# A change to a kernel

A Trainium2 kernel in raw Bass. Each change is traced through the code before it is run; then its result is given, and at the end why.

## The inputs

From the reference program:

~~~python
kernel_name = 'mk_adaln_ffn_d2_seqx_r8_ae1ce8'
~~~

The reference program's inputs, by name, type and shape:

~~~text
x: float32 [64, 32, 512]
cond_128: float32 [64, 128]
fside_S_0: float32 [32]
L0_cond_W0: float32 [128, 128]
L0_cond_b0: float32 [128]
L0_cond_W1: float32 [128, 128]
L0_cond_b1: float32 [128]
L0_cond_W2: float32 [128, 8]
L0_cond_b2: float32 [8]
L0_cond_weight: float32 [8, 32, 32, 1]
L0_cond_bias_k: float32 [8, 32]
L0_ffn_gate_q: int32 [1376, 512]
L0_ffn_gate_scale: float32 [1376]
L0_ffn_gate_A: float32 [512, 32]
L0_ffn_gate_B: float32 [32, 1376]
L0_ffn_up_q: int32 [1376, 512]
L0_ffn_up_scale: float32 [1376]
L0_ffn_up_A: float32 [512, 32]
L0_ffn_up_B: float32 [32, 1376]
L0_ffn_down_q: int32 [512, 1376]
L0_ffn_down_scale: float32 [512]
L0_ffn_down_A: float32 [1376, 32]
L0_ffn_down_B: float32 [32, 512]
L1_cond_weight: float32 [32, 8, 9]
L1_cond_c_weight: float32 [32, 128]
L1_ffn_weight: float32 [512, 512]
~~~

## The kernel

This version passes the check below. Parts that the changes do not touch are left out, as marked.

~~~python
from contextlib import ExitStack
from concourse import mybir
F32 = mybir.dt.float32
F32R = mybir.dt.float32r
BF16 = mybir.dt.bfloat16
I32 = mybir.dt.int32
ACT = mybir.ActivationFunctionType
ALU = mybir.AluOpType
AX_X = mybir.AxisListType.X
AX_XY = mybir.AxisListType.XY
P = 128
B, S, H = 64, 32, 512
TOKENS = B * S
I = 1376
R = 32
EXPERTS = 8
TAPS, PAD = 9, 4
CONV_GROUPS = 4
Q_ZERO, Q_STEP, LR_SCALE = 7.5, 0.005, 0.02
FP8_MAX, AMAX_MIN = 448.0, 1e-12
HC = H // P
HALF = H // 2
IC = -(-I // P)
GROUPS = TOKENS // P
GB = P // S
TILE = 512
TILES = TOKENS // TILE
TG = TILE // P
PHASES = 16
PLACES = H // PHASES
EDGE = 2 * PAD
CG = S // CONV_GROUPS
PAIRS = CONV_GROUPS // 2
STEPS = ((4, 6, 6),) + ((8, 8),) * (TILES - 2) + ((8, 6, 2),)
RING = 8
# ... lines 36 to 43 stand in the diff
LATE = GROUPS - TG
ACCUMULATED = (0, 1, 2, 3)
FUSED = (4, 5, 6, 8, 9, 12, 13)
# ... lines 47 to 55 left out
LAST_BANKS = (3, 5)
LAST_COLUMNS = TILE // 2
W_SPREAD = 5
# ... lines 59 to 71 stand in the diff
          lr_a, lr_b, down_q, down_s, down_a, down_b, conv_w, ctx_w, fside, ffn_w,
          batch_mask, ident_in, turned, edges, ffn_turned, bias_row, lr_b_rows, out):
    with ExitStack() as ctx:
        def sb(name, shape, dt, stack=ctx):
            return stack.enter_context(nc.sbuf_tensor(name, shape, dt))
        def sem(name):
            return ctx.enter_context(nc.semaphore(name))
        ps = ctx.enter_context(nc.psum_tensor("ps", [P, 8, 512], F32))
# ... lines 80 to 85 left out
        mix_kept = sb("mix_kept", [P, H], F32)
        diag = sb("diag", [P, P], F32)
        ident = sb("ident", [P, P], F32)
# ... lines 89 to 97 left out
        lr_a_w = sb("lr_a_w", [P, HC, 2, 2, R], F32R)
        down_sb = sb("down_sb", [P, H], F32)
        agg_b = sb("agg_b", [P, TOKENS], F32)
        mix = sb("mix", [P, GROUPS, P], F32)
# ... lines 102 to 106 left out
        s_sum = sb("s_sum", [P, 2, R], F32)
        ident_r = sb("ident_r", [P, P], F32R)
        t4d = sb("t4d", [P, TILE], F32R)
        phase1 = ExitStack()
        gate_w = sb("gate_w", [P, HC * I], F32R, phase1)
        up_w = sb("up_w", [P, HC * I], F32R, phase1)
        h_hi = sb("h_hi", [P, IC, TILE], F32R, phase1)
# ... lines 114 to 132 stand in the diff
        att_bias = sb("att_bias", [P, TILE // S, S], F32, early)
        pad_small = sb("pad_small", [P, SPARE], F32, early)
        stage_lr_a = sb("stage_lr_a", [P, HC, 2, R], F32, early)
# ... lines 136 to 142 stand in the diff
        lr_b_parts = sb("lr_b_parts", [P, 2, 2, LRC], F32R, early)
        warm_ones = sb("warm_ones", [P, TILE], BF16, early)
        pad_lr = sb("pad_lr", [P, 2 * I + H - 6 * LRC - TILE // 2], F32, early)
# ... lines 146 to 154 stand in the diff
        t16 = sb("t16", [P, TILES, PHASES, P], BF16, phase2)
        m16 = sb("m16", [P, 2, 2 * H], BF16, phase2)
        v_plus = sb("v_plus", [P, 2, 2 * H], F32, phase2)
# ... lines 158 to 160 left out
        def plain(ap):
            return ap.bitcast(F32)
# ... lines 163 to 201 left out
        logit_mm = sem("logit_mm")
        soft = sem("soft")
        exp_done = sem("exp_done")
# ... lines 205 to 212 stand in the diff
        aggb_mm, aggb_ready = sem("aggb_mm"), sem("aggb_ready")
        row_mm, row_ready, row_stored, row_in = sem("row_mm"), sem("row_ready"), sem("row_stored"), sem("row_in")
        ctx_mm, ctx_sum = sem("ctx_mm"), sem("ctx_sum")
# ... lines 216 to 218 left out
        lra_hi, lra_ready = sem("lra_hi"), sem("lra_ready")
# ... lines 220 to 328 left out
        def part_rows(p, m, v):
            return p[(2 * m + v) * R:(2 * m + v + 1) * R]
        def out_rows(g):
# ... lines 332 to 341 stand in the diff
            rows = x_nat[:, g, :].rearrange("p (k n) -> p k n", n=PLACES)
            engine.dma_start(turned[t].rearrange("p (k g n) -> p k g n", g=TG, n=PLACES)[:, :, gi, :],
                             rows).then_inc(done, 16)
            edge = edges[t].rearrange("p (k g n) -> p k g n", g=TG, n=PLACES)[:, :, gi, :]
            for at, into, of in ((0, 1, 0), (PAD, 0, 1)):
                engine.dma_start(edge[:, at:at + PAD, into:into + PLACES - 1],
                                 rows[:, at:at + PAD, of:of + PLACES - 1]).then_inc(done, 16)
        block = ctx.enter_context(nc.Block())
        @block.sync
        def _(sp):
            sp.dma_start(cond_in_sb[:], cond_pack).then_inc(cond_in, 16)
            sp.dma_start(cond_w_sb[:], cond_w).then_inc(mixw_in, 16)
            sp.dma_start(cond_w_left[:], cond_w_rest).then_inc(mixw_in, 16)
            sp.dma_start(ident[:], ident_in).then_inc(ident_loaded, 16)
            sp.dma_start(bias_k_sb[:], bias_k).then_inc(bias_k_in, 16)
            sp.dma_start(stage_lr_b[:].rearrange("p m n -> p (m n)"), lr_b).then_inc(lrb_in, 16)
            sp.dma_start(x_nat[:, 0:TG, :], x_tile(x, 0)).then_inc(x_in[0], 16)
            sp.dma_start(stage_lr_a[:].rearrange("p c m r -> p (c m r)"), lr_a).then_inc(lr_in, 16)
# ... lines 360 to 372 left out
            sp.dma_start(lr_b_rows.rearrange("m v r (c n) -> (r c) m v n", n=LRC),
                         plain(lr_b_parts[:])).then_inc(lrb_stored, 16)
# ... lines 375 to 393 left out
            for t in range(TILES):
                sp.dma_start(edges[t].rearrange("p (k q) -> p k q", q=P),
                             zeros[:].unsqueeze(1).to_broadcast([P, EDGE, P])).then_inc(edge_zero, 16)
# ... lines 397 to 416 left out
            for g in range(LATE):
                if g == LATE - 1:
                    sp.wait_ge(cond_mm, TILES * HC)
# ... lines 420 to 424 left out
            sp.wait_ge(wq_step, W_STEPS * HC)
# ... lines 426 to 447 left out
        def _(pe):
            mm = nc.tensor.matmul
            def keep_clock(n):
                for _ in range(n):
                    mm(ps[:, 7, :], warm_ones[:, 0:P], warm_ones[:], start=True, stop=True)
            pe.wait_ge(const_set, 2)
            keep_clock(WARM[0])
            pe.wait_ge(cond_in, 16)
            mm(ps[:, 0, 0:B], w0_sb, cond_sb, start=True, stop=True).then_inc(h0_mm, 1)
            keep_clock(WARM[1])
            pe.wait_ge(h0_act, 1)
            mm(ps[:, 1, 0:B], w1_sb, h0[:], start=True, stop=True).then_inc(h1_mm, 1)
            keep_clock(WARM[2])
            pe.wait_ge(h1_act, 1)
            mm(ps[0:B, 2, 0:EXPERTS], h1[:], w2_sb, start=True, stop=True).then_inc(logit_mm, 1)
# ... lines 463 to 478 stand in the diff
            def condition(t):
# ... lines 480 to 487 stand in the diff
                    last.then_inc(cond_mm, 1)
            def down_turn(t, j):
# ... lines 490 to 492 left out
                mm(ps[:, 5 + 2 * (j % 2), 0:P], s4[:, n % 2, :], ident_r[:], start=True, stop=True).then_inc(turn_mm, 1)
# ... lines 494 to 505 left out
            def down(t, j):
# ... lines 507 to 512 left out
                for ic in range(IC):
# ... lines 514 to 524 left out
                    for part in (h_hi, h_lo):
                        first, end = ic == 0 and part is h_hi, ic == IC - 1 and part is h_lo
                        for m in range(2):
                            last = mm(ps[:, 4 + 2 * (j % 2) + m, 0:HALF + R], part[0:k, ic, j * P:(j + 1) * P],
                                      down_w[0:k, ic, m, :], start=first, stop=end)
                last.then_inc(down_mm, 1)
# ... lines 531 to 533 left out
            def quantised_part(t, ic, m, c, part):
# ... lines 535 to 538 left out
                last = mm(ps[0:k, bank(ic, 2 * m), :], w[:, H * ic + c * k:H * ic + (c + 1) * k], part[:, c, :],
                          start=c == 0 and part is x1_hi, stop=c == HC - 1 and part is x1_lo)
                if c == HC - 1 and part is x1_lo:
                    last.then_inc(q_mm, 1)
# ... lines 543 to 551 left out
            def spread(col, to, mm_sem):
                mm(to, amax[:, col:col + 1].to_broadcast([P, P]), ident[:], start=True, stop=True).then_inc(mm_sem, 1)
            def convolve(n):
# ... lines 555 to 563 left out
                to = ps[:, n % CONV_BANKS, :]
                for c in range(CONV_GROUPS):
                    mm(to[:, c * P:(c + 1) * P], xt[n % XT][:, c, :], conv_wt[:, c, :], start=c == 0, stop=False)
                for r in range(PAIRS):
                    last = mm(to.rearrange("p (c q) -> p c q", q=P)[:, 2 * r:2 * r + 2, 0:EDGE * CG],
# ... lines 569 to 571 left out
                if n in BIAS_ON_PE:
                    last = mm(to.rearrange("p (c f o) -> p c f o", c=CONV_GROUPS, f=PHASES),
# ... lines 574 to 577 left out
                last.then_inc(conv_mm, 1)
            def convolve_last():
# ... lines 580 to 582 left out
                for r in range(PAIRS):
                    to = last_half(r)
                    mm(to.rearrange("p (c f o) -> p c f o", c=2, f=PHASES), ctx_pick[:],
                       ctx_rhs[:, n, r * 2 * CG:(r + 1) * 2 * CG].rearrange("p (c o) -> p c o", o=CG).unsqueeze(
                           2).to_broadcast([P, 2, PHASES, CG]), start=True, stop=False)
                    for c in range(2):
                        mm(to[:, c * P:(c + 1) * P], xt[n % XT][:, 2 * r + c, :], conv_wt[:, 2 * r + c, :],
                           start=False, stop=False)
# ... lines 591 to 597 stand in the diff
                pe.wait_ge(ctx_in, 3 * 16)
                for m in range(2):
                    last = mm(ps[m * B:(m + 1) * B, 3, 0:S], cond_sb, stage_ctx_w[:], start=True, stop=True)
                last.then_inc(ctx_mm, 1)
            for t in range(TILES):
                for c in range(HC):
                    pe.wait_ge(x1_hi_ready, t * HC + c + 1)
                    if t == 0:
                        quantised_part(0, 0, 0, c, x1_hi)
                        quantised_part(0, 0, 1, c, x1_hi)
                        if c == 0:
                            pe.wait_ge(lra_ready, 1)
                        low_rank_a(c, x1_hi)
                        quantised_part(0, 1, 0, c, x1_hi)
                    pe.wait_ge(x1_lo_ready, t * HC + c + 1)
                    if t > 0:
                        low_rank_a(c, x1_hi)
                    last = low_rank_a(c, x1_lo)
                    if c == HC - 1:
                        last.then_inc(p_mm, 1)
                    if t > 0 and c == HC - 1:
                        down_turn(t - 1, TG - 1)
                    if t == 0 and c == HC - 1:
                        mm(ps[0:B, FIRST_BANK[0], 0:S], att_t[:], bias_k_sb[:], start=True, stop=True).then_inc(row_mm, 1)
# ... lines 622 to 664 left out
                            pe.wait_ge(w_steps, 1)
                        pe.wait_ge((g_ready, u_ready)[m], t * IC + ic - 1)
                        low_rank(t, ic, m)
# ... lines 668 to 675 stand in the diff
                if n == 0:
                    down_turn(TILES - 1, TG - 1)
                if n == 1:
                    down_low_rank(TILES - 1, TG - 1)
            def keep_clock_late(n):
                for _ in range(n):
                    mm(ps[:, 7, :], t16[:, 0, 0, :], flat(t16[:, 0, 0:TG, :]), start=True, stop=True)
# ... lines 683 to 690 left out
            def add_input(g):
                if g >= 8:
                    wait_evicted(pe, g - 8)
                mm(ps[:, g % 8, :], diag[:], x_nat[:, g, :], start=True, stop=False).then_inc(add_mm, 1)
# ... lines 695 to 701 left out
            for n, (t, f0, k) in enumerate(steps):
# ... lines 703 to 709 left out
                for f in range(f0, f0 + k):
                    for gi in range(TG):
                        rows = slice(gi * PLACES, (gi + 1) * PLACES)
                        last = mm(ps[:, (t * TG + gi) % 8, :], q_fp8[rows, n % BUFS, (f - f0) * P:(f - f0 + 1) * P],
                                  ffn_rows[2 * f // PHASES][rows, f % (PHASES // 2), :],
                                  start=f == 0 and not fused(t * TG + gi), stop=f == PHASES - 1)
                        if f == f0 + k - 1:
                            last.then_inc(ffn_mm, 1)
# ... lines 718 to 720 left out
        def _(act):
            copy, activation = ACT.Copy, nc.scalar.activation
# ... lines 723 to 728 left out
            activation(h0[:], ps[:, 0, 0:B], ACT.Gelu, bias=b0_sb).then_inc(h0_act, 1)
            act.wait_ge(h1_mm, 1)
            activation(h1[:], ps[:, 1, 0:B], ACT.Gelu, bias=b1_sb).then_inc(h1_act, 1)
            load_table(1, ACT.Exp)
            act.wait_ge(soft, 2)
# ... lines 734 to 747 stand in the diff
            def split_mixed(t):
                for c in range(HC):
                    split_high(t, c)
            def swap_parts(t):
                act.wait_ge(p_mm, t + 1)
                for m in range(2):
                    for v in range(2):
# ... lines 755 to 773 stand in the diff
                activation(down_b4[:], stage_down_b[:], copy).then_inc(down_hi, 1)
                activation(ident_r[:], ident[:], copy)
            def repeated_high(t):
                for m, rows in enumerate(high_rows):
                    act.wait_ge(p_sum_ready, 2 * t + m + 1)
                    activation(t4[m][rows], p_sum[rows], copy).then_inc(t4_hi_ready, 1)
            def context_high():
                act.wait_ge(ctx_sum, 1)
                activation(ctx_parts[:], y_buf[:, 0, 0:S], copy).then_inc(ctx_hi, 1)
            def convolution_high():
                act.wait_ge(conv_in, 16)
                act.wait_ge(ctx_in, 3 * 16)
                activation(ctx_pick[:], stage_mask[:, GROUPS:], copy).then_inc(ctx_ready, 1)
# ... lines 787 to 793 left out
            def keep_turned(t, j):
                n = t * TG + j
                act.wait_ge(turn_mm, n + 1)
                activation(t4d[:, j * P:(j + 1) * P], ps[:, 5 + 2 * (j % 2), 0:P], copy).then_inc(t4d_ready, 1)
            def h_high(t, ic):
# ... lines 799 to 801 left out
                activation(h_hi[0:k, ic, :], a_buf[0:k, ic % 2, :], copy).then_inc(h_hi_ready, 1)
# ... lines 803 to 807 left out
            def conv_evict(n):
                act.wait_ge(conv_mm, n + 1)
                act.wait_ge(amax_ready, n + 1)
                activation(conv_columns(n), conv_bank(n), copy).then_inc(z_act, 1)
            def conv_evict_raw(n):
                act.wait_ge(conv_mm, n + 1)
                activation(conv_columns(n), conv_bank(n), copy).then_inc(z_raw, 1)
            def conv_evict_last():
                n = GROUPS - 1
                for r in range(PAIRS):
                    act.wait_ge(conv_half, r + 1)
                    act.wait_ge(amax_ready, n + r + 1)
                    last = activation(conv_columns(n)[:, :, 2 * r:2 * r + 2, :],
                                      last_half(r).rearrange("p (c f o) -> p f c o", c=2, f=PHASES), copy)
                last.then_inc(z_act, 1)
            def unit_diagonal():
                act.wait_ge(w_steps, 6)
                activation(diag[:], ident[:], copy, scale=w_unit_inv).then_inc(diag_unit, 1)
            for t in range(TILES):
# ... lines 827 to 832 left out
                for ic in range(IC):
# ... lines 834 to 845 left out
                    activation(b_buf[0:k, ic % 2, :], ps[0:k, bank(ic, 2), :], copy,
# ... lines 847 to 851 left out
                    if ic == 1 and t == 0:
                        context_high()
                    if ic == 3 and t == 0:
# ... lines 855 to 862 stand in the diff
                            act.wait_ge(w_steps, 6)
                        else:
                            act.wait_ge(wq_step, (c - 1) * W_STEPS + 1)
                        activation(w_abs16, ffn_f[:, c * H:(c + 1) * H], ACT.Abs,
# ... lines 867 to 873 stand in the diff
                    sum_high(t, j)
                    if j == 2 and t < TILES - 1:
                        split_mixed(t + 1)
# ... lines 877 to 914 left out
            activation(out_scale, x_max, copy, scale=w_unit).then_inc(out_scale_ready, 1)
# ... lines 916 to 918 left out
            for g in range(GROUPS):
# ... lines 920 to 923 left out
                if moved_by_act(g):
# ... lines 925 to 927 left out
                    activation(x_nat[:, g, :], ps[:, g % 8, :], copy, scale=out_scale).then_inc(o_act, 1)
            wait_evicted(act, LATE + 1)
# ... lines 930 to 940 stand in the diff
            nc.gpsimd.dma_start(bias_row, row_sb).then_inc(row_stored, 16)
            for t in range(TILES):
                for ic in range(IC):
                    n = t * IC + ic
                    k = width(ic)
                    if t > 0:
                        pool.wait_ge(h_hi_ready, n + 1)
                        nc.gpsimd.tensor_tensor(h_lo[0:k, ic, :], a_buf[0:k, ic % 2, :], plain(h_hi[0:k, ic, :]),
                                                ALU.subtract).then_inc(h_lo_ready, 1)
# ... lines 950 to 955 left out
                for j in range(TG if t + 1 < TILES else TG - 1):
                    n = t * TG + j
                    pool.wait_ge(y_ready, n + 1)
                    nc.gpsimd.tensor_tensor(x_nat[:, n, :], y_buf[:, j % 2, :], x_nat[:, n, :],
                                            ALU.add).then_inc(x2_ready, 1)
            pool.wait_ge(bias_kept, 1)
            for n in BIAS_BY_POOL:
                pool.wait_ge(z_raw, counted(n, BIAS_BY_POOL))
                nc.gpsimd.tensor_tensor(conv_columns(n), conv_columns(n), slot_bias(n), ALU.add).then_inc(z_pool, 1)
            pool.wait_ge(diag_unit, 1)
            pool.wait_ge(x_steps, 2)
            nc.gpsimd.tensor_scalar(diag[:], diag[:], x_inv, None, ALU.mult).then_inc(diag_ready, 1)
            pool.wait_ge(x2_out, len(ACCUMULATED) * 16)
            for g in ACCUMULATED:
                wait_evicted(pool, g)
                nc.gpsimd.dma_start(out_rows(g), x_nat[:, g, :], accum_op=ALU.add).then_inc(out_added, 16)
        @block.vector
        def _(dve):
            v = nc.vector
            v.memset(ones[:], 1.0).then_inc(const_set, 1)
            v.memset(minus_min, -ROUND_MIN)
            for floor in (X_MAX, W_ALL - 1):
# ... lines 978 to 988 stand in the diff
            v.tensor_reduce(stat[:, 0:1], logits[:], AX_X, ALU.max, negate=True).then_inc(soft, 1)
# ... lines 990 to 1002 stand in the diff
            dve.wait_ge(att_bias_zero, 1)
# ... lines 1004 to 1015 stand in the diff
            def split_mixed(t):
                for c in range(HC):
                    dve.wait_ge(cond_mm, t * HC + c + 1)
# ... lines 1019 to 1024 stand in the diff
                split_low(t, HC - 1)
            def split_low(t, c):
                dve.wait_ge(x1_hi_ready, t * HC + c + 1)
                v.tensor_tensor(x1_lo[:, c, :], split_buf[c], plain(x1_hi[:, c, :]),
                                ALU.subtract).then_inc(x1_lo_ready, 1)
            def add_parts(t):
                for m, rows in enumerate(high_rows):
# ... lines 1032 to 1042 stand in the diff
            dve.wait_ge(row_mm, 1)
            v.tensor_copy(row_sb, ps[0:B, FIRST_BANK[0], 0:S]).then_inc(row_ready, 1)
            for n in range(4, EARLY):
                convert(n)
            dve.wait_ge(scale_in, 2 * 16)
            v.tensor_scalar(gate_sc[:], gate_sc[:], Q_STEP, None, ALU.mult).then_inc(scale_ready, 1)
            v.tensor_scalar(up_sc[:], up_sc[:], Q_STEP, None, ALU.mult).then_inc(scale_ready, 1)
            add_parts(0)
            def context_sum():
                dve.wait_ge(ctx_in, 3 * 16)
                dve.wait_ge(ctx_mm, 1)
                v.tensor_tensor(y_buf[:, 0, 0:S], ps[:, 3, 0:S], stage_side[:], ALU.add).then_inc(ctx_sum, 1)
            def context_full():
                dve.wait_ge(ctx_hi, 1)
                v.tensor_tensor(ctx_parts[B:P], y_buf[B:P, 0, 0:S], plain(ctx_parts[B:P]),
                                ALU.subtract).then_inc(ctx_low, 1)
                dve.wait_ge(ctx_low, 1)
                v.tensor_tensor(ctx_rhs[:], plain(ctx_parts[:]).unsqueeze(1).to_broadcast([P, GROUPS, S]),
                                stage_mask[:, 0:GROUPS].unsqueeze(2).to_broadcast([P, GROUPS, S]),
                                ALU.mult).then_inc(ctx_ready, 1)
# ... lines 1063 to 1067 left out
            def down_b_low():
                dve.wait_ge(down_hi, 2)
                rows = slice(2 * R, P)
                v.tensor_tensor(down_b4[rows, :], stage_down_b[rows, :], plain(down_b4[rows, :]),
                                ALU.subtract).then_inc(down_ready, 1)
            def down_scaled(t, j):
# ... lines 1074 to 1076 left out
                v.tensor_reduce(s_sum[:, n % 2, :], ps[:, x:x + 2, HALF:HALF + R].rearrange("p m r -> p r m"), AX_X,
                                ALU.add).then_inc(sum_ready, 1)
                if n >= 2:
                    dve.wait_ge(x2_ready, n - 1)
                v.tensor_tensor(y_buf[:, j % 2, :].rearrange("p (m n) -> p m n", m=2), ps[:, x:x + 2, 0:HALF],
                                down_sb[:].rearrange("p (m n) -> p m n", m=2), ALU.mult).then_inc(yq_ready, 1)
            def sum_low(t, j):
                n = t * TG + j
                dve.wait_ge(s4_hi_ready, n + 1)
                v.scalar_tensor_tensor(halves(s4, n)[:, 1], s_sum[:, n % 2, :].unsqueeze(1).to_broadcast([P, 2, R]),
                                       LR_SCALE, plain(halves(s4, n)[:, 0]), ALU.mult, ALU.subtract).then_inc(s4_ready, 1)
            def down_sum(t, j):
# ... lines 1089 to 1091 left out
                v.tensor_tensor(y_buf[:, j % 2, :], ps[:, 4 + 2 * (j % 2), :], y_buf[:, j % 2, :],
                                ALU.add).then_inc(y_ready, 1)
            def largest_of(row_mm, rows, at, largest, steps_done):
                dve.wait_ge(row_mm, rows)
                v.tensor_reduce(largest, ps[:, at, 0:rows * P], AX_X, ALU.max).then_inc(steps_done, 1)
# ... lines 1097 to 1104 left out
            def weight_largest():
                dve.wait_ge(wmax_part, HC)
                dve.wait_ge(floor_set, 2)
                v.tensor_reduce(amax[:, W_ALL:W_ALL + 1], amax[:, W_MAX:W_ALL], AX_X, ALU.max).then_inc(wmax, 1)
            def weight_scale():
                inverse_of(w_max, w_inv, w_steps)
                v.tensor_scalar(w_scale, w_inv, FP8_MAX, None, ALU.mult).then_inc(w_steps, 1)
                v.tensor_scalar(w_round, w_inv, FP8_MAX, ROUND_SCALE, ALU.mult,
                                ALU.mult).then_inc(w_steps, 1)
                v.tensor_scalar(w_unit, w_max, 1.0 / FP8_MAX, -1.0 / FP8_MAX, ALU.mult,
                                ALU.mult).then_inc(w_steps, 1)
# ... lines 1116 to 1242 left out
            def round_from(n, t, f0, k):
# ... lines 1244 to 1249 left out
                v.tensor_scalar(m16[:, n % 2, 0:k * P], flat(t16[:, t, f0:f0 + k, :]), x_round, ROUND_MIN,
                                ALU.mult, ALU.max).then_inc(m_ready, 1)
            def add_round(n, t, f0, k):
                if n in BY_ACT:
# ... lines 1254 to 1256 left out
                    v.scalar_tensor_tensor(v_plus[:, n % 2, 0:k * P], above[a % ACT_BUFS][:, 0:k * P], ROUND_MIN,
                                           scaled[a % ACT_BUFS][:, 0:k * P], ALU.add, ALU.add).then_inc(
# ... lines 1259 to 1263 left out
                v.scalar_tensor_tensor(v_plus[:, n % 2, 0:k * P], flat(t_t[:, t, f0:f0 + k, :]), x_scale,
                                       m16[:, n % 2, 0:k * P], ALU.mult, ALU.add).then_inc(v_plus_ready, 1)
            def subtract(n, t, f0, k):
# ... lines 1267 to 1270 left out
                if n in BY_ACT:
                    v.scalar_tensor_tensor(q, above[BY_ACT.index(n) % ACT_BUFS][:, 0:k * P], ROUND_MIN, v_sum,
                                           ALU.add, ALU.subtract).then_inc(q_fp8_ready, 1)
                else:
                    v.tensor_tensor(q, m16[:, n % 2, 0:k * P], v_sum, ALU.subtract).then_inc(q_fp8_ready, 1)
            def output(t):
                for g in range(t * TG, (t + 1) * TG):
                    if not moved_by_act(g):
                        dve.wait_ge(out_scale_ready, 1)
                        dve.wait_ge(ffn_mm, TG * last_step[t] + g % TG + 1)
                        v.scalar_tensor_tensor(x_nat[:, g, :], ps[:, g % 8, :], out_scale, x_nat[:, g, :],
                                               ALU.mult, ALU.add).then_inc(o_dve, 1)
# ... lines 1283 to 1294 left out
def kernel(x, cond_128, fside_S_0, L0_cond_W0, L0_cond_b0, L0_cond_W1, L0_cond_b1, L0_cond_W2, L0_cond_b2,
# ... lines 1296 to 1305 left out
    order, t_order = places[:, into_order].T.reshape(-1), places[:, of_order].T.reshape(-1)
    def chunked(w):
        w = a(w).T[order].reshape(HC, P, I)
        return np.concatenate([w[:, :, ic * P:ic * P + width(ic)].transpose(1, 0, 2).reshape(P, -1)
                               for ic in range(IC)], axis=1)
    def by_chunk(w):
        w = a(w)
        w = np.concatenate([w, np.zeros((IC * P - I,) + w.shape[1:], w.dtype)])
        return w.reshape(IC, P, -1).transpose(1, 0, 2).reshape(P, -1)
# ... lines 1315 to 1327 stand in the diff
    edge_w = np.zeros((2, CG, EDGE, PAIRS, 2, EDGE, CG), w.dtype)
    for m in range(CONV_GROUPS):
        same = slice(m * CG, (m + 1) * CG)
        for at, of in enumerate(of_order):
            for row, into in enumerate(into_order):
                if 0 <= into - of + PAD < TAPS:
                    conv_w[:, row, m, at] = w[same, :, into - of + PAD].T
                over = into - PHASES if row < PAD else into + PHASES
                if row < EDGE and 0 <= over - of + PAD < TAPS:
                    edge_w[m % 2, :, row, m // 2, m % 2, at] = w[same, :, over - of + PAD].T
    conv_w = np.concatenate([conv_w.reshape(P, CONV_GROUPS, P), edge_w.reshape(P, PAIRS, P)], axis=1)
    batch = np.arange(P)[:, None] % B
    batch_mask = np.concatenate([batch // (TG * GB) * GB + batch % GB == np.arange(GROUPS),
# ... lines 1341 to 1348 stand in the diff
        "lr_b": np.stack([a(w).reshape(P, LRC) for w in (L0_ffn_gate_B, L0_ffn_up_B)], axis=1).reshape(P, -1),
        "down_q": by_chunk(a(L0_ffn_down_q)[order].T), "down_s": broadcast(a(L0_ffn_down_scale)[order], P),
        "down_a": by_chunk(L0_ffn_down_A), "down_b": np.tile(a(L0_ffn_down_B)[:, order], (4, 1)),
        "conv_w": conv_w.reshape(P, -1), "ctx_w": a(L1_cond_c_weight).T,
        "fside": broadcast(fside_S_0, P),
        "ffn_w": a(L1_ffn_weight)[t_order][:, order].reshape(HC, P, H).transpose(1, 0, 2).reshape(P, -1),
        "batch_mask": batch_mask, "ident": np.eye(P, dtype=np.float32),
    }
    arrays = {f"in_{k}": np.ascontiguousarray(v) for k, v in arrays.items()}
# ... lines 1358 to 1371 left out
~~~

## The check

Each version is built for the chip and then run in the instruction-level simulator with its race detector on. The run must end, and the outputs must be finite and agree with the reference within bounds. A version can fail by a data race, a semaphore race, a deadlock, NaN or inf, wrong values, a read of memory that it has not written, or a refusal by the build. The simulator fills memory that was never written with NaN and refuses most reads of bytes that still belong to an earlier tile.

## Change 1, to the kernel above

~~~diff
--- before.py
+++ after.py
@@ -36,8 +36,8 @@
 BUFS = 3
 WARM = (4, 2, 2, 6, 3)
 LRC = R * I // P
-MIX_BANK, BIAS_BANK = 5, 4
-FIRST_BANK = (6, 3, 7, MIX_BANK)
+TURN_BANK, BIAS_BANK = 6, 4
+FIRST_BANK = (6, 5, 7, 3)
 EARLY = 6
 XT = 12
 CONV_BANKS = 4
@@ -59,13 +59,14 @@
 W_EACH = 3
 W_STEPS = 4
 ROUND_SCALE, ROUND_MIN = 2.0 ** 20, 1.5 * 2.0 ** 14
-COND_WIDTHS = (B, P, P, EXPERTS, 1, 1, EXPERTS, 1, 1)
+COND_WIDTHS = (B, P, P, EXPERTS, 1, 1, EXPERTS, 1, 1, 1)
 PARTS = 4
 STACKED = PARTS * EXPERTS
 SPARE = 1856
 COND_AT = tuple(sum(COND_WIDTHS[:n]) for n in range(len(COND_WIDTHS)))
 COND_COLS = sum(COND_WIDTHS)
 OB = P // S
+OC = S // OB
 def width(ic):
     return min(P, I - ic * P)
 def build(nc, x, cond_pack, cond_w, cond_w_rest, bias_k, gate_q, up_q, gate_s, up_s,
@@ -114,19 +115,20 @@
         h_lo = sb("h_lo", [P, IC, TILE], F32R, phase1)
         phase1.close()
         early = ExitStack()
-        pad_gate = sb("pad_gate", [P, 2 * HC * I - 4 * (S // OB) * P], F32, early)
-        cond_w_sb = sb("cond_w_sb", [STACKED, S // OB * P], F32, early)
-        cond_w_left = sb("cond_w_left", [STACKED, S // OB * P], F32, early)
-        cond_w_hi = sb("cond_w_hi", [STACKED, S // OB * P], F32R, early)
-        cond_w_parts = sb("cond_w_parts", [STACKED, S // OB, P], F32R, early)
+        pad_gate = sb("pad_gate", [P, 2 * HC * I - (3 + GB) * OC * S], F32, early)
+        cond_w_sb = sb("cond_w_sb", [P, OC * S], F32, early)
+        cond_w_left = sb("cond_w_left", [P, OC * S], F32, early)
+        cond_w_hi = sb("cond_w_hi", [P, OC * S], F32R, early)
+        cond_w_parts = sb("cond_w_parts", [P, OC, GB, S], F32R, early)
         cond_in_sb = sb("cond_in_sb", [P, COND_COLS], F32, early)
         h0 = sb("h0", [P, B], F32, early)
         h1 = sb("h1", [P, B], F32, early)
         logits = sb("logits", [B, EXPERTS], F32, early)
         probs = sb("probs", [B, EXPERTS], F32, early)
-        att = sb("att", [B, PARTS + PARTS // 2, EXPERTS], F32, early)
-        att_hi = sb("att_hi", [STACKED, B], F32R, early)
-        att_parts = sb("att_parts", [STACKED, B], F32R, early)
+        att = sb("att", [B, OB * PARTS, EXPERTS], F32, early)
+        att_hi = sb("att_hi", [P, B], F32R, early)
+        att_whole = sb("att_whole", [P, B], F32, early)
+        att_parts = sb("att_parts", [P, B], F32R, early)
         att_t = sb("att_t", [EXPERTS, B], F32, early)
         stat = sb("stat", [B, 6], F32, early)
         bias_k_sb = sb("bias_k_sb", [EXPERTS, S], F32, early)
@@ -136,7 +138,7 @@
         stage_mask = sb("stage_mask", [P, GROUPS + P], F32, early)
         stage_side = sb("stage_side", [P, S], F32, early)
         stage_ctx_w = sb("stage_ctx_w", [P, S], F32, early)
-        used = 4 * (COND_COLS + 2 * B + (2 + PARTS * 3 // 2) * EXPERTS + 3 * B + 6 + S + TILE + SPARE + HC * 2 * R
+        used = 4 * (COND_COLS + 2 * B + (2 + OB * PARTS) * EXPERTS + 4 * B + 6 + S + TILE + SPARE + HC * 2 * R
                     + GROUPS + P + S + S)
         pad_h = sb("pad_h", [P, (4 * IC * TILE - used) // 4 + 32], F32, early)
         stage_lr_b = sb("stage_lr_b", [P, 2, LRC], F32, early)
@@ -146,9 +148,9 @@
         stage_down_b = sb("stage_down_b", [P, H], F32, early)
         stage_down_a = sb("stage_down_a", [P, IC, R], F32, early)
         early.close()
-        cond_sb, w0_sb, w1_sb, w2_sb, b0_sb, b1_sb, b2_sb, w_sign, att_sign = (
+        cond_sb, w0_sb, w1_sb, w2_sb, b0_sb, b1_sb, b2_sb, w_sign, att_sign, att_kept = (
             cond_in_sb[0:rows, COND_AT[n]:COND_AT[n] + COND_WIDTHS[n]]
-            for n, rows in enumerate((P, P, P, P, P, P, B, STACKED, STACKED)))
+            for n, rows in enumerate((P, P, P, P, P, P, B, P, P, P)))
         phase2 = ExitStack()
         t_t = sb("t_t", [P, TILES, PHASES, P], F32, phase2)
         xt_own = sb("xt_own", [P, 2 * HC * I - HC * TOKENS], F32, phase2)
@@ -205,8 +207,9 @@
         att_tr = sem("att_tr")
         att_ready = sem("att_ready")
         mix_mm = sem("mix_mm")
-        mix_ready, mix_saved, mix_rest = sem("mix_ready"), sem("mix_saved"), sem("mix_rest")
-        att_hi_ready, att_parts_ready, att_zero = sem("att_hi_ready"), sem("att_parts_ready"), sem("att_zero")
+        mix_ready, mix_rest = sem("mix_ready"), sem("mix_rest")
+        att_whole_ready = sem("att_whole_ready")
+        att_hi_ready, att_parts_ready = sem("att_hi_ready"), sem("att_parts_ready")
         att_bias_zero = sem("att_bias_zero")
         mixw_hi, mixw_ready = sem("mixw_hi"), sem("mixw_ready")
         bias_k_in, ident_loaded = sem("bias_k_in"), sem("ident_loaded")
@@ -332,10 +335,9 @@
             return out[g * P:(g + 1) * P, :]
         def x_tile(dram, t):
             return dram[t * TILE:(t + 1) * TILE, :].rearrange("(g p) h -> p g h", p=P)
-        def mix_cells(src, q, b, g0, g1):
-            cells = src[q * S:(q + 1) * S, :].rearrange("p (o g b) -> p b g o", g=GROUPS, b=GB)[:, b, g0:g1]
-            blocks = mix[b * S:(b + 1) * S, g0:g1, b * S:(b + 1) * S].rearrange("p g (o q) -> p q g o", q=OB)[:, q]
-            return blocks, cells
+        def mix_cells(b, g0, g1):
+            cells = ps[b * S:(b + 1) * S, 0:OB, :].rearrange("p r (o g b) -> p b g o r", g=GROUPS, b=GB)[:, b, g0:g1]
+            return mix[b * S:(b + 1) * S, g0:g1, b * S:(b + 1) * S].rearrange("p g (o r) -> p g o r", r=OB), cells
         row_sb = y_buf[0:B, 0, P:P + S]
         def store(engine, g, done):
             t, gi = divmod(g, TG)
@@ -463,16 +465,19 @@
             keep_clock(WARM[3])
             pe.wait_ge(soft, 4)
             pe.wait_ge(ident_loaded, 16)
-            pe.wait_ge(att_zero, 1)
-            for at, to in ((PARTS // 2, 3), (0, 2)):
-                nc.tensor.transpose(ps[0:STACKED, to, 0:B], att[:, at:at + PARTS, :].rearrange("b n k -> b (n k)"),
-                                    ident[0:B, 0:B]).then_inc(att_tr, 1)
+            nc.tensor.transpose(ps[:, TURN_BANK, 0:B], att[:].rearrange("b n k -> b (n k)"),
+                                ident[0:B, 0:B]).then_inc(att_tr, 1)
             keep_clock(WARM[4])
             pe.wait_ge(att_parts_ready, 1)
             pe.wait_ge(mixw_ready, 1)
-            for o in range(S // OB):
-                last = mm(ps[:, MIX_BANK, o * B:(o + 1) * B], cond_w_parts[:, o, :], att_parts[:], start=True, stop=True)
-            last.then_inc(mix_mm, 1)
+            for o in range(OC):
+                for r in range(OB):
+                    rows = slice(r * STACKED, (r + 1) * STACKED)
+                    last = mm(ps[:, r, o * B:(o + 1) * B],
+                              cond_w_parts[rows, o].rearrange("k b i -> k (b i)"),
+                              att_parts[rows, :], start=True, stop=True)
+                    if o == OC - 1:
+                        last.then_inc(mix_mm, 1)
             pe.wait_ge(att_ready, 2)
             mm(ps[:, BIAS_BANK, :], ones[:], att_bias[:].rearrange("k b s -> k (b s)"),
                start=True, stop=True).then_inc(aggb_mm, 1)
@@ -480,8 +485,8 @@
                 pe.wait_ge(x_in[t], 16)
                 for c in range(HC):
                     to = FIRST_BANK[c] if t == 0 else c
-                    if to == MIX_BANK:
-                        pe.wait_ge(mix_saved, 1)
+                    if t == 0 and to == BIAS_BANK - 1:
+                        pe.wait_ge(mix_rest, GB)
                     for g in range(t * TG, (t + 1) * TG):
                         last = mm(ps[:, to, (g % TG) * P:(g % TG + 1) * P], x_nat[:, g, c * P:(c + 1) * P],
                                   mix[:, g, :], start=True, stop=True)
@@ -591,7 +596,6 @@
                     mm(to.rearrange("p (c q) -> p c q", q=P)[:, :, 0:EDGE * CG], xt[n % XT][:, CONV_GROUPS + r, :],
                        conv_wt[:, CONV_GROUPS + r, :].rearrange("p (c q) -> p c q", c=2), start=False,
                        stop=True).then_inc(conv_half, 1)
-            keep_clock(4)
             pe.wait_ge(mix_ready, 2)
             condition(0)
             def context():
@@ -668,8 +672,6 @@
                 for j in range(TG):
                     down(t, j)
                     if t + 1 < TILES and j == TG - 2:
-                        if t == 0:
-                            pe.wait_ge(mix_rest, OB * GB)
                         condition(t + 1)
             for n in range(GROUPS - 1):
                 convolve(n)
@@ -734,14 +736,15 @@
             activation(probs[:], logits[:], ACT.Exp, bias=stat[:, 0:1], accum_out=stat[:, 1:2]).then_inc(exp_done, 1)
             act.wait_ge(lrb_in, 16)
             activation(lr_b_parts[:, :, 0, :], stage_lr_b[:], copy).then_inc(lrb_hi, 1)
-            act.wait_ge(att_tr, 2)
-            activation(att_hi[:], ps[0:STACKED, 3, 0:B], copy).then_inc(att_hi_ready, 1)
-            act.wait_ge(mix_mm, 1)
+            act.wait_ge(att_tr, 1)
+            activation(att_hi[:], ps[:, TURN_BANK, 0:B], copy).then_inc(att_hi_ready, 1)
+            act.wait_ge(mix_mm, OB)
             act.wait_ge(mix_zero, 1)
-            for q in range(2, OB):
-                for b in range(GB):
-                    last = activation(*mix_cells(ps[:, MIX_BANK, :], q, b, 0, TG), copy)
+            for b in range(2, GB):
+                last = activation(*mix_cells(b, 0, TG), copy)
             last.then_inc(mix_ready, 1)
+            def spread_rest(b):
+                activation(*mix_cells(b, TG, GROUPS), copy).then_inc(mix_rest, 1)
             def split_high(t, c):
                 act.wait_ge(xs_ready, t * HC + c + 1)
                 activation(x1_hi[:, c, :], split_buf[c], copy).then_inc(x1_hi_ready, 1)
@@ -755,19 +758,15 @@
                         last = activation(part_rows(p_swap, m, v), part_rows(ps[:, bank(0, 1), :], m, 1 - v), copy,
                                           scale=LR_SCALE)
                     last.then_inc(p_swapped, 1)
+            spread_rest(2)
+            act.wait_ge(aggb_mm, 1)
+            activation(agg_b[:, 0:TILE], ps[:, BIAS_BANK, :], copy).then_inc(aggb_ready, 1)
+            spread_rest(3)
             act.wait_ge(lr_in, 16)
             activation(lr_a_w[:, :, :, 0, :], stage_lr_a[:], copy).then_inc(lra_hi, 1)
-            act.wait_ge(aggb_mm, 1)
-            activation(agg_b[:, 0:TILE], ps[:, BIAS_BANK, :], copy).then_inc(aggb_ready, 1)
-            act.wait_ge(mix_ready, 2)
-            activation(mix_kept[:], ps[:, MIX_BANK, :], copy).then_inc(mix_saved, 1)
             split_mixed(0)
             load_table(2, ACT.Silu)
             swap_parts(0)
-            def spread_rest(q):
-                act.wait_ge(mix_saved, 1)
-                for b in range(GB):
-                    activation(*mix_cells(mix_kept[:], q, b, TG, GROUPS), copy).then_inc(mix_rest, 1)
             def down_weights_high():
                 act.wait_ge(down_in, 3 * 16)
                 activation(down_w[:, :, 0, HALF:], stage_down_a[:], copy).then_inc(down_hi, 1)
@@ -855,8 +854,6 @@
                         convolution_high()
                     act.wait_ge(g_ready, n + 1)
                     activation(a_buf[0:k, ic % 2, :], a_buf[0:k, ic % 2, :], ACT.Silu).then_inc(silu_ready, 1)
-                    if t == 0 and 4 <= ic < 4 + OB:
-                        spread_rest(ic - 4)
                     if t == TILES - 1 and W_SPREAD <= ic < W_SPREAD + HC:
                         c = ic - W_SPREAD
                         if c == 0:
@@ -867,7 +864,6 @@
                                    scale=w_round).then_inc(w_abs, 1)
                 h_high(t, IC - 1)
                 if t == TILES - 1:
-                    act.wait_ge(mix_rest, OB * GB)
                     act.wait_ge(bias_mm, 1)
                     activation(conv_bias[:], ps[:, 3, :], copy).then_inc(bias_kept, 1)
                 for j in range(TG - 1):
@@ -930,11 +926,11 @@
             act.dma_start(out_rows(LATE + 1), x_nat[:, LATE + 1, :]).then_inc(out_done, 16)
         @block.gpsimd
         def _(pool):
-            nc.gpsimd.memset(att[:, 0:PARTS // 2, :], 0.0).then_inc(att_zero, 1)
             nc.gpsimd.memset(mix[:], 0.0).then_inc(mix_zero, 1)
             nc.gpsimd.memset(att_bias[:], 0.0).then_inc(att_bias_zero, 1)
             nc.gpsimd.memset(zeros[:], 0.0).then_inc(zero_set, 1)
             pool.wait_ge(lrb_hi, 1)
+            pool.wait_ge(att_ready, 2)
             nc.gpsimd.tensor_tensor(lr_b_parts[:, :, 1, :], stage_lr_b[:], plain(lr_b_parts[:, :, 0, :]),
                                     ALU.subtract).then_inc(lrb_ready, 1)
             pool.wait_ge(row_ready, 1)
@@ -978,11 +974,13 @@
                 v.memset(amax[:, floor:floor + 1], AMAX_MIN).then_inc(floor_set, 1)
             v.memset(warm_ones[:], 1.0).then_inc(const_set, 1)
             dve.wait_ge(mixw_in, 2 * 16)
-            v.tensor_copy(cond_w_hi[:], cond_w_sb[:]).then_inc(mixw_hi, 1)
             dve.wait_ge(cond_in, 16)
+            v.tensor_scalar(cond_w_hi[:], cond_w_sb[:], w_sign, None, ALU.mult).then_inc(mixw_hi, 1)
             dve.wait_ge(mixw_hi, 1)
-            v.scalar_tensor_tensor(cond_w_parts[:].rearrange("k o p -> k (o p)"), plain(cond_w_hi[:]), w_sign,
-                                   cond_w_left[:], ALU.mult, ALU.add).then_inc(mixw_ready, 1)
+            def in_places(w):
+                return w.rearrange("k (o i) -> k o i", i=S).unsqueeze(2).to_broadcast([P, OC, GB, S])
+            v.tensor_tensor(cond_w_parts[:], in_places(plain(cond_w_hi[:])), in_places(cond_w_left[:]),
+                            ALU.add).then_inc(mixw_ready, 1)
             dve.wait_ge(logit_mm, 1)
             v.tensor_tensor(logits[:], ps[0:B, 2, 0:EXPERTS], b2_sb, ALU.add).then_inc(soft, 1)
             dve.wait_ge(soft, 1)
@@ -990,13 +988,15 @@
             dve.wait_ge(exp_done, 1)
             v.reciprocal(stat[:, 2:3], stat[:, 1:2]).then_inc(soft, 1)
             dve.wait_ge(soft, 3)
-            v.tensor_scalar(att[:, PARTS // 2:, :], probs[:].unsqueeze(1).to_broadcast([B, PARTS, EXPERTS]),
+            v.tensor_scalar(att[:], probs[:].unsqueeze(1).to_broadcast([B, OB * PARTS, EXPERTS]),
                             stat[:, 2:3], None, ALU.mult).then_inc(soft, 1)
-            dve.wait_ge(att_tr, 2)
+            dve.wait_ge(att_tr, 1)
+            v.tensor_scalar(att_whole[:], ps[:, TURN_BANK, 0:B], att_kept, None, ALU.mult).then_inc(att_whole_ready, 1)
             dve.wait_ge(att_hi_ready, 1)
-            v.scalar_tensor_tensor(att_parts[:], plain(att_hi[:]), att_sign, ps[0:STACKED, 2, 0:B], ALU.mult,
+            dve.wait_ge(att_whole_ready, 1)
+            v.scalar_tensor_tensor(att_parts[:], plain(att_hi[:]), att_sign, att_whole[:], ALU.mult,
                                    ALU.add).then_inc(att_parts_ready, 1)
-            v.tensor_copy(att_t[:], ps[0:EXPERTS, 3, 0:B]).then_inc(att_ready, 1)
+            v.tensor_copy(att_t[:], ps[0:EXPERTS, TURN_BANK, 0:B]).then_inc(att_ready, 1)
             dve.wait_ge(att_ready, 1)
             dve.wait_ge(bias_k_in, 16)
             first = TILE // S
@@ -1004,12 +1004,13 @@
             v.tensor_tensor(att_bias[0:EXPERTS], att_t[:, 0:first].unsqueeze(2).to_broadcast([EXPERTS, first, S]),
                             bias_k_sb[:].unsqueeze(1).to_broadcast([EXPERTS, first, S]),
                             ALU.mult).then_inc(att_ready, 1)
-            dve.wait_ge(mix_mm, 1)
+            dve.wait_ge(mix_mm, OB)
             dve.wait_ge(mix_zero, 1)
-            for q in range(2):
-                for b in range(GB):
-                    last = v.tensor_copy(*mix_cells(ps[:, MIX_BANK, :], q, b, 0, TG))
+            for b in range(2):
+                last = v.tensor_copy(*mix_cells(b, 0, TG))
             last.then_inc(mix_ready, 1)
+            for b in range(2):
+                v.tensor_copy(*mix_cells(b, TG, GROUPS)).then_inc(mix_rest, 1)
             def convert(n):
                 dve.wait_ge(q_in[n % RING], 16 * (n // RING + 1))
                 v.tensor_scalar(slot_weights(n), slot_values(n), Q_ZERO, None, ALU.subtract).then_inc(q_ready, 1)
@@ -1019,6 +1020,12 @@
                     v.tensor_tensor(split_buf[c], ps[:, FIRST_BANK[c] if t == 0 else c, :], agg_b[:, t * TILE:(t + 1) * TILE],
                                     ALU.add).then_inc(xs_ready, 1)
                     if c == 0 and t == 0:
+                        convert(0)
+                        convert(1)
+                        dve.wait_ge(lra_hi, 1)
+                        v.tensor_tensor(lr_a_w[:, :, :, 1, :], stage_lr_a[:], plain(lr_a_w[:, :, :, 0, :]),
+                                        ALU.subtract).then_inc(lra_ready, 1)
+                    if c == 1 and t == 0:
                         convert(2)
                     if c > 0:
                         split_low(t, c - 1)
@@ -1032,11 +1039,6 @@
                     dve.wait_ge(p_swapped, 2 * t + m + 1)
                     v.scalar_tensor_tensor(p_sum[rows], ps[rows, bank(0, 1), :], LR_SCALE, p_swap[rows], ALU.mult,
                                            ALU.add).then_inc(p_sum_ready, 1)
-            convert(0)
-            convert(1)
-            dve.wait_ge(lra_hi, 1)
-            v.tensor_tensor(lr_a_w[:, :, :, 1, :], stage_lr_a[:], plain(lr_a_w[:, :, :, 0, :]),
-                            ALU.subtract).then_inc(lra_ready, 1)
             dve.wait_ge(aggb_ready, 1)
             split_mixed(0)
             convert(3)
@@ -1315,13 +1317,13 @@
     def broadcast(w, n):
         return np.broadcast_to(a(w)[None, :], (n, len(w)))
     def in_parts(values):
-        return np.repeat(np.array(values, np.float32), EXPERTS)[:, None]
-    cond_w = a(L0_cond_weight).reshape(EXPERTS, S * S)
+        return np.tile(np.repeat(np.array(values, np.float32), EXPERTS), OB)[:, None]
+    cond_w = a(L0_cond_weight).reshape(EXPERTS, OC, OB, S).transpose(2, 0, 1, 3).reshape(OB, EXPERTS, OC * S)
     lr_a = np.stack([a(L0_ffn_gate_A)[order], a(L0_ffn_up_A)[order]], axis=1).reshape(HC, P, 2 * R).transpose(1, 0, 2)
     cond_pack = np.zeros((P, COND_COLS), np.float32)
     for at, w in zip(COND_AT, (a(cond_128).T, a(L0_cond_W0), a(L0_cond_W1), a(L0_cond_W2), a(L0_cond_b0)[:, None],
                                a(L0_cond_b1)[:, None], broadcast(L0_cond_b2, B), in_parts((1, -1, 1, -1)),
-                               in_parts((1, 1, -1, -1)))):
+                               in_parts((1, 1, -1, -1)), in_parts((0, 0, 1, 1)))):
         cond_pack[:w.shape[0], at:at + w.shape[1]] = w
     w = a(L1_cond_weight)
     conv_w = np.zeros((CG, PHASES, CONV_GROUPS, PHASES, CG), w.dtype)
@@ -1341,8 +1343,9 @@
                                  batch // GB % TG == np.arange(P) // PLACES], axis=1).astype(np.float32)
     arrays = {
         "x": a(x).reshape(TOKENS, H)[:, order], "cond_pack": cond_pack,
-        "cond_w": np.concatenate([cond_w] * PARTS),
-        "cond_w_rest": np.concatenate([np.zeros_like(cond_w), cond_w] * (PARTS // 2)), "bias_k": a(L0_cond_bias_k),
+        "cond_w": np.stack([cond_w] * PARTS, axis=1).reshape(P, -1),
+        "cond_w_rest": np.stack([np.zeros_like(cond_w), cond_w] * (PARTS // 2), axis=1).reshape(P, -1),
+        "bias_k": a(L0_cond_bias_k),
         "gate_q": chunked(L0_ffn_gate_q), "up_q": chunked(L0_ffn_up_q),
         "gate_s": by_chunk(L0_ffn_gate_scale), "up_s": by_chunk(L0_ffn_up_scale),
         "lr_a": lr_a.reshape(P, -1),
~~~

### Trace

1. The diff, in order.
- Constants: `MIX_BANK` goes, `TURN_BANK = 6`, `FIRST_BANK = (6, 5, 7, 3)`, a tenth cond column, `OC = 8`.
- SBUF: `cond_w_sb`, `cond_w_left`, `cond_w_hi` become [128, 256]; `cond_w_parts` [128, 8, 4, 32]; `att` [64, 16, 8]; new `att_whole`; `pad_gate` and `used` adjusted; new name `att_kept`.
- Semaphores: `mix_saved` and `att_zero` go, `att_whole_ready` comes.
- `mix_cells(b, g0, g1)` reads PSUM banks 0 to 3.
- PE: one transpose into bank 6; 32 row-tiled matmuls into banks 0 to 3; `condition` waits `mix_rest >= 4` at t = 0, bank 3; `keep_clock(4)` and the `mix_rest >= 16` wait go.
- ACT: `att_hi` from bank 6; mix copies for b = 2, 3; `spread_rest` moved early; its late `mix_rest` wait goes.
- Pool: memset of `att` goes, wait on `att_ready` added.
- DVE: sign folded into `cond_w_hi`; `att_whole` from bank 6; mix copies for b = 0, 1; `convert(0)`, `convert(1)` and the `lr_a_w` low part move into `split_mixed`.
- Host: new layouts of `cond_w`, `cond_w_rest`, sign columns.

2. Space. `pad_gate` gives up (3 + 4)·8·32 = 1792 words; the four tensors take 3·256 + 8·4·32 = 1792. `used` counts `att` as 16·8 words and four B-wide tensors (`att_hi`, `att_whole`, `att_parts`, `att_t`) beside `h0`, `h1`. The overlay offsets hold.

3. Bank 6 after the transpose. PE writes `ps[:, 6, 0:64]` on all 128 partitions (input [64, 128]) and raises `att_tr` to 1. Two engines wait on that same value:
- ACT: `act.wait_ge(att_tr, 1)`, then `activation(att_hi[:], ps[:, TURN_BANK, 0:B], copy)`.
- DVE: `dve.wait_ge(att_tr, 1)`, then `v.tensor_scalar(att_whole[:], ps[:, TURN_BANK, 0:B], att_kept, ...)`.

Does anything order these reads? `dve.wait_ge(att_hi_ready, 1)` now stands after the `att_whole` instruction. ACT does not wait on `att_whole_ready`. DVE's last step before is the `att` product, which the transpose itself waits on (`soft >= 4`), so DVE sits at `att_tr`. ACT's last step is the `lr_b_parts` copy behind `lrb_in`. In the earlier version ACT read bank 3, and DVE touched banks 2 and 3 only after `att_hi_ready`.

The Trainium skill, "PSUM — Partial Sum Buffer", states that two engines on one bank and quadrant at once raise `PSUM_COLLISION`, a ScalarE read against a VectorE read included, and that colliding readers mostly get wrong data. Both reads here span four quadrants of bank 6 with no semaphore between them: an unordered pair on every schedule.

4. The other bank 6 accesses. `v.tensor_copy(att_t[:], ps[0:EXPERTS, 6, 0:B])` follows the `att_hi_ready` wait, so it is behind ACT. `condition(0)`, c = 0, overwrites bank 6 after `mix_ready >= 2`. DVE's increment comes later in its queue than `att_t`, and DVE waited `att_ready >= 1` on it. ACT's read is covered through `att_hi_ready`, `att_parts_ready`. Closed by those waits.

5. The mix matmuls. For o = 0, r = 0..3: rows 0:32, 32:64, 64:96, 96:128, output `ps[:, r, 0:64]`; o = 7 writes columns 448:512. Each row tile has its own bank, which is what the skill's PSUM page requires of different row tiles. `lhsT` is [32, 128], contiguous over (b i). All carry `start=True`; only bits are cleared, data stays. `mix_mm` rises four times at o = 7, and both readers wait for 4. Earlier readers of banks 0, 1, 2 (`h0`, `h1`, `logits`) are behind `h0_act`, `h1_act` and `soft >= 4`, all waited by PE. No overwrite hazard.

6. The mix copies. `mix_cells(b, ...)` reads `ps[b*32:(b+1)*32, 0:4, :]`: quadrant b of banks 0 to 3. DVE takes b = 0, 1, ACT b = 2, 3, both for `0:TG` and for `TG:GROUPS`. Same banks, different quadrants, which the same page says ran clean. The column split is 8·16·4 = 512. Views are [32, 4, 8, 4] first, [32, 12, 8, 4] after, on both sides: three free dims. Writes to `mix` are on disjoint partitions, after `mix_zero`. Whether the simulator guards by quadrant or by whole bank the Trainium skill does not say; by bank this would be a second conflict of the kind in step 3.

7. PE writes beside those reads. `BIAS_BANK` 4 is outside 0:4. `condition(0)` uses banks 6, 5, 7 for c = 0..2, and for c = 3 `to == 3` waits `mix_rest >= 4`. `mix_rest` gets two increments from DVE and two from ACT, total 4; only the full count is awaited in the printed lines. That wait precedes every later PE write to banks 0 to 3 and every read of `mix[:, 4:16]`, so the removed `mix_rest >= 16` waits are replaced. The ACT wait removed before the `conv_bias` copy guarded `mix_kept`, no longer written by these lines. Bank 7 is the `keep_clock` target, and PE order puts those matmuls before c = 2.

8. Deadlock. PE at c = 3 needs `spread_rest(3)`, which needs only `aggb_mm`, raised before `condition(0)`. DVE's `mix_rest` copies precede `split_mixed`. In `split_mixed(0)`, c = 0, DVE waits `lra_hi`; ACT raises it after `spread_rest(3)` and `lr_in`, before its `split_high` waits `xs_ready`. PE waits `lra_ready` after `x1_hi_ready >= 1`; DVE raises it before needing `cond_mm >= 2`, already issued. Pool's `att_ready >= 2` depends on DVE alone, whose path there needs `att_bias_zero`, raised earlier by Pool. The `convert` order stays 0, 1, 2, 3. No cycle shows.

9. Values. Partition = r·32 + part·8 + expert on both operands. `att` holds the probabilities 16 times, so the transpose fills all 128 rows. Weights: signs (1, -1, 1, -1) plus rest (0, w, 0, w) give hi, lo, hi, lo; rounding of -w is taken as symmetric. Attention: `att_sign` (1, 1, -1, -1) plus `att_kept` (0, 0, 1, 1) give hi, hi, lo, lo. The four cross terms are present. Output index o·4 + r matches `reshape(EXPERTS, OC, OB, S)` and `(o r)` in `mix`. `att_kept` is column `COND_AT[9]`, loaded under `cond_in`, which DVE now waits on before `w_sign` is read. `att` is fully written, so the dropped memset is not missed. The final bias row at bank 6 (`FIRST_BANK[0]`) is unchanged.

10. Operands. `att_whole` has one PSUM tensor input and an SBUF pointer scalar; `att_parts` has two SBUF inputs starting at partition 0; `in_places` broadcasts give three free dims. PSUM writes are 4-byte. Whether the builder takes float32r matmuls on 32-row tiles at partitions 32, 64 and 96 with a 128-column output is not shown by the printed lines.

11. Weighing. Space, counts, values and liveness close. A build refusal in step 10 is possible but unsupported. The pair in step 3 is certain to be unordered and is met early, right after the transpose and before the mix matmuls; step 6 would only add to the same class. The forecast is a PSUM bank conflict on bank 6 between ACT's `att_hi` copy and DVE's `att_whole` product.

Verdict before the run: it fails with a data race (chance of passing: 30 in 100).

### Result

The version failed with a data race.

~~~text
PsumBankConflict: PSUM bank conflict (core 0): Activation READ(ps) and the earlier DVE READ(ps) both use PSUM bank 6, partitions 0-31, and nothing orders them: the earlier instruction is DVE instruction #12 and engine Activation is only synchronized with DVE instructions through #11.
Prior Instruction I-3612 : DVE TensorScalarPtr wait:S[att_tr]>=1 out=[dt.float32@att_whole_set:[[64, 128], [1, 64]]] in=[dt.float32@ps_set+3072:[[4096, 128], [1, 64]], dt.float32@cond_in_sb_set+340:[[341, 128], [1, 1]]] op0=AluOpType.mult reverse0=False op1=AluOpType.bypass reverse1=False apply_transpose=False is_tensor_scalar_addr=False is_scalar_tensor_tensor=False is_tensor_tensor_scan=False negate_second_output=False  update:S[att_whole_ready]++1
Current Instruction I-2770 : ACT Activation wait:S[att_tr]>=1 out=[dt.float32r@att_hi_set:[[64, 128], [1, 64]]] in=[dt.float32@ps_set+3072:[[4096, 128], [1, 64]], 0, 1, 0] func=ActivationFunctionType.Copy  update:S[att_hi_ready]++1
~~~

## Trying a fix

Step 3 found this fault. Activation's I-2770, filling `att_hi`, and DVE #12, I-3612, filling `att_whole`, wait only for `att_tr` at 1 and read bank 6; Activation knows DVE through #11, the `att` product. Moving DVE's existing `att_hi_ready` wait ahead, so that one read waits for the other, suffices.

~~~diff
--- before.py
+++ after.py
@@ -992,6 +992,6 @@
                             stat[:, 2:3], None, ALU.mult).then_inc(soft, 1)
             dve.wait_ge(att_tr, 1)
+            dve.wait_ge(att_hi_ready, 1)
             v.tensor_scalar(att_whole[:], ps[:, TURN_BANK, 0:B], att_kept, None, ALU.mult).then_inc(att_whole_ready, 1)
-            dve.wait_ge(att_hi_ready, 1)
             dve.wait_ge(att_whole_ready, 1)
             v.scalar_tensor_tensor(att_parts[:], plain(att_hi[:]), att_sign, att_whole[:], ALU.mult,
~~~

DVE now reads bank 6 only after ACT's `att_hi` copy has raised `att_hi_ready`; ACT needs nothing from `att_whole`, so no cycle arises and no count changes. The `att_t` copy stays behind the same wait. The message names partitions 0-31, so the guard seems to go by quadrant and the split mix copies should pass. The remaining risk is a later fault that the early stop hid, in the row-tiled matmuls, the moved overlays or left-out lines. Chance of passing: 83 in 100.

The patched version passed the check.

The pass confirms the cure: DVE's bank 6 reads now follow ACT's, and one order between them was enough. It gives up only the overlap of `att_hi` with `att_whole`. The forecast's "ACT needs nothing from `att_whole`" is too wide: ACT's later `mix_mm` wait depends on it through `att_parts`. No cycle follows, since the `att_hi` copy comes first. The patched version was not run on a chip.

## Why change 1 failed

The rule comes from the Trainium skill, "PSUM — Partial Sum Buffer", and the message agrees with it: two engines may not use one bank and quadrant at once, even when both only read.

Before the change, DVE read bank 3, the bank that ACT copied, only after `att_hi_ready`.

A run on a chip would be harmed whenever the reads overlap: that page reports `PSUM_COLLISION` and mostly wrong data. This kernel on a chip: not run.

The trace in hindsight. Step 3 decided it. One aside in step 3 is too wide: in the earlier version DVE had already read bank 2 for `logits`, before `att_hi_ready`; only bank 3, and the transposed data in bank 2, waited for it. The forecast does not rest on that aside.

The patched version keeps the mix copies and the row-tiled matmuls unchanged, and its pass settles two doubts. For step 6, the simulator accepts DVE and ACT in different quadrants of banks 0 to 3, so that was no second fault. For step 10, the build takes the float32r matmuls on 32-row tiles. Step 9's symmetric rounding of -w was an assumption, and the values passed within bounds. Step 7's account of `mix_kept` and later PE writes, and step 8's "No cycle shows", rested partly on left-out lines.

To carry over. When a change merges two PSUM results into one bank, or moves a PSUM read ahead of a wait, list every engine that the producer's semaphore releases. Accesses by two engines to the same bank and quadrant, reads included, need an order between them, by one wait or through a chain of waits; otherwise give them separate banks or quadrants.
